# A change to a kernel

A Trainium2 kernel in Tile for eight cores. Each change is traced through the code before it is run; then its result is given, and at the end why.

## The inputs

From the reference program:

~~~python
kernel_name = 'mk_adj_preln_d4_adj_r2_86c03c'
~~~

The reference program's inputs, by name, type and shape, before any split over the cores:

~~~text
x: bfloat16 [4096, 64]
adj: bfloat16 [4096, 4096]
L0_gnn_t: bfloat16 [1]
L1_gnn_weight: bfloat16 [64, 64]
L2_gnn_W: bfloat16 [64, 64]
L2_gnn_b: bfloat16 [64]
L3_gnn_W_gat: bfloat16 [64, 64]
L3_gnn_a_gat: bfloat16 [128, 1]
L3_gnn_w_ih_e: bfloat16 [192, 128]
L3_gnn_w_hh_e: bfloat16 [192, 64]
L3_gnn_b_ih_e: bfloat16 [192]
L3_gnn_b_hh_e: bfloat16 [192]
L3_gnn_w_ih_n: bfloat16 [192, 64]
L3_gnn_w_hh_n: bfloat16 [192, 64]
L3_gnn_b_ih_n: bfloat16 [192]
L3_gnn_b_hh_n: bfloat16 [192]
~~~

## The kernel

This version passes the check below.

~~~python
import concourse.bass as bass
from concourse import mybir
BF = mybir.dt.bfloat16
F32 = mybir.dt.float32
ALU = mybir.AluOpType
ACT = mybir.ActivationFunctionType
EPS = 1e-5
NEG = -9.0e15
ABSENT = 3.0e38
def input_shard_spec():
    ax = ("core_a", "core_b", "hbm")
    return {"adj": (ax, None), "x": (ax, None)}
def kernel(tc, ins, outs):
    nc = tc.nc
    V, S, G, T = nc.vector, nc.scalar, nc.gpsimd, nc.tensor
    adj, x, out = ins["adj"], ins["x"], outs[0]
    with (
        tc.sbuf_pool(name="sb", bufs=1) as sb,
        tc.psum_pool(name="ps", bufs=1) as pp,
    ):
        def bank(i, shape, dt=F32, name="pk"):
            return pp.tile(shape, dt, name=name, tag=f"bank{i}")
        h0g = sb.tile([128, 8, 256], BF, name="h0g")
        h1g = sb.tile([128, 8, 256], BF, name="h1g")
        h2g = [sb.tile([128, 8, 128], BF, name=f"h2g{i}") for i in range(2)]
        h3g = [sb.tile([128, 8, 128], BF, name=f"h3g{i}") for i in range(2)]
        og = [sb.tile([64, 8, 256], BF, name=f"og{i}") for i in range(2)]
        E = mybir.EngineType
        with (
            tc.collective(
                replica_groups=[list(range(8))],
                shared_outs=[t[:] for t in (h0g, h1g, *h2g, *h3g, *og)],
                sems=8,
            ) as cc,
            tc.manual_schedule(engines={E.PE, E.DVE, E.Activation, E.Pool, E.SP}),
        ):
            _body(nc, tc, V, S, G, T, sb, bank, cc, ins, adj, x, out, h0g, h1g, h2g, h3g, og)
SYNC = mybir.DependencyInfo(mybir.DependencyClass.Sync, mybir.DependencyReason.DATA)
AX = mybir.AxisListType.X
EARLY = 7
PAIRS = ((2, 3), (4, 5), (1, 7), (2, 3), (4, 5), (7, 0))
ON_ACT = {(c, a) for c in (0, 1, 2, 5, 12) for a in range(2)} | {(15, 1)}
def _body(nc, tc, V, S, G, T, sb, bank, cc, ins, adj, x, out, h0g, h1g, h2g, h3g, og):
    lo, hi = slice(0, 64), slice(64, 128)
    x0 = sb.tile([128, 4, 64], BF, name="x0")
    nc.sync.dma_start(out=x0[:].rearrange("p (u v) f -> p u v f", u=2), in_=x[:, :].rearrange("(u p v) f -> p u v f", u=2, p=128))
    nat = [sb.tile([128, 8, 2, 512], BF, name=f"nat{i}") for i in range(2)]
    adj_v = adj[:, :].rearrange("(u p v) c -> u p v c", u=2, p=128)
    def load_chunk(i):
        hf, r = divmod(i, 8)
        return nc.sync.dma_start(out=nat[hf][:, r], in_=adj_v[hf, :, :, 512 * r : 512 * (r + 1)])
    w1 = sb.tile([128, 64], BF, name="w1")
    w2 = sb.tile([128, 64], BF, name="w2")
    b2 = sb.tile([128, 64], BF, name="b2")
    wg = sb.tile([128, 64], BF, name="wg")
    a12 = sb.tile([64, 2], BF, name="a12")
    wie = sb.tile([96, 2, 128], BF, name="wie")
    whe = sb.tile([96, 2, 64], BF, name="whe")
    win = sb.tile([96, 2, 64], BF, name="win")
    whn = sb.tile([96, 2, 64], BF, name="whn")
    bia = sb.tile([65, 4, 192], BF, name="bia")
    dg = sb.tile([128, 4], BF, name="dg")
    ident = sb.tile([128, 128], BF, name="ident")
    identf = sb.tile([128, 128], F32, name="identf")
    eps = sb.tile([128, 1], F32, name="eps")
    ones = sb.tile([128, 512], BF, name="ones")
    cols = sb.tile([128, 1], F32, name="cols")
    V.memset(ones[:], 1.0)
    eps100 = sb.tile([128, 1], F32, name="eps100")
    V.memset(eps[:], EPS)
    V.memset(eps100[:], 100.0 * EPS)
    V.memset(cols[:], 1.0)
    G.memset(identf[:], 1.0)
    G.affine_select(out=identf[:], in_=identf[:], compare_op=ALU.is_equal, fill=0.0, base=0, pattern=[[-1, 128]], channel_multiplier=1)
    G.tensor_copy(ident[:], identf[:])
    warm = bank(3, [128, 512], name="warm")
    for i in range(5):
        T.matmul(warm[:], lhsT=ones[:, 0:128], rhs=ones[:], start=True, stop=True)
    def load_twice(t, n):
        w = ins[n][:, :]
        nc.sync.dma_start(out=t[:], in_=bass.AP(w.tensor, w.offset, [[0, 2], [64, 64], [1, 64]]))
    for c in range(EARLY):
        load_chunk(c)
    load_twice(w1, "L1_gnn_weight")
    pid = nc.sync.partition_id()
    xc = sb.tile([128, 4, 64], F32, name="xc")
    mu = sb.tile([128, 4], F32, name="mu")
    def rows(hf):
        return slice(2 * hf, 2 * hf + 2)
    junk = [sb.tile([128, 2, 64], F32, name=f"junk{i}") for i in range(2)]
    class Norm:
        def __init__(self, tag, hf):
            self.hf = hf
            self.junk = junk[hf]
            self.ssq = sb.tile([128, 2], F32, name="ssq" + tag)
            self.sd = sb.tile([128, 2], F32, name="sd" + tag)
            self.rstd = sb.tile([128, 2], F32, name="rstd" + tag)
        def square(self, src):
            for j in range(2):
                m = 2 * self.hf + j
                V.scalar_tensor_tensor(out=self.junk[:, j, :], in0=src[:, m, :], scalar=1.0, in1=src[:, m, :], op0=ALU.mult, op1=ALU.mult, accum_out=self.ssq[:, j : j + 1])
        def square_act(self):
            for j in range(2):
                S.activation(out=self.junk[:, j, :], in_=xc[:, 2 * self.hf + j, :], func=ACT.Square, accum_out=self.ssq[:, j : j + 1])
        def root(self):
            S.activation(out=self.sd[:], in_=self.ssq[:], func=ACT.Sqrt, bias=eps[:], scale=1.0 / 64)
        def root_tenfold(self):
            S.activation(out=self.sd[:], in_=self.ssq[:], func=ACT.Sqrt, bias=eps100[:], scale=100.0 / 64)
        def invert(self):
            V.reciprocal(self.rstd[:], self.sd[:])
        def scale(self, dst, src=None):
            self.invert()
            return V.scalar_tensor_tensor(out=dst[:, rows(self.hf), :], in0=xc[:, rows(self.hf), :] if src is None else src, scalar=0.0, in1=self.rstd[:].unsqueeze(2).to_broadcast([128, 2, 64]), op0=ALU.max, op1=ALU.mult)
    def total(dst, src):
        V.tensor_reduce(out=dst, in_=src, axis=AX, op=ALU.add)
    def send(i, dst, src):
        inc = cc.remote_dma_broadcast_einops(dst, src, remote_sem=cc.sems[i], repeat="R p f -> S p R f")
        cc.wait_inc(cc.sems[i], inc, acquire=[dst])
    def flat(t, hf):
        return t[:, rows(hf), :].rearrange("p a b -> p (a b)")
    aT = [sb.tile([128, 8, 2, 512], BF, name=f"aT{i}") for i in range(2)]
    mP = [sb.tile([128, 8, 2, 512], BF, name=f"mP{i}") for i in range(2)]
    low = sb.tile([128, 32], F32, name="low")
    mX = sb.tile([128, 8, 2, 2, 512], BF, name="mX")
    jnk = mX[:, 7, 1].rearrange("p a c -> p (a c)")
    ALL = range(8)
    def pick(mat, r, t):
        return mat[:, r, t // 2, bass.ds(t % 2, 256, step=2)]
    def tiles(hg, rs):
        return [(r, t, hg[:, r, 64 * t : 64 * t + 64]) for r in rs for t in range(4)]
    def pieces(hg, pc):
        return [(r, 2 * pc + t2, hg[pc][:, r, 64 * t2 : 64 * t2 + 64]) for r in ALL for t2 in range(2)]
    def product(acc, mat, hs, first, last):
        n = len(hs)
        for i, (r, t, h) in enumerate(hs):
            g = i % 2
            T.matmul(acc[64 * g : 64 * g + 64, :], lhsT=h, rhs=pick(mat, r, t), start=first and i < 2, stop=last and i >= n - 2)
    pts = {}
    def transpose(c):
        hf, r = divmod(c, 8)
        pts[c] = [bank(PAIRS[c % 3 if c < 8 else 3 + (c - 8) % 3][a], [128, 2, 2, 64], name=f"pt{a}") for a in range(2)]
        src = nat[hf][:, r].bitcast(F32)
        for u in range(2):
            for j in range(2):
                for a in range(2):
                    h = slice(64 * a, 64 * a + 64)
                    T.transpose(pts[c][a][:, u, j, :], src[h, j, 128 * u : 128 * u + 128], identf[h, h])
    def evacuate(c, halves=(0, 1)):
        hf, r = divmod(c, 8)
        dst = aT[hf][:, r].rearrange("p u (j a c) -> p u j a c", j=2, a=2)
        for a in halves:
            src = pts[c][a][:].rearrange("p u j c -> p (u j c)").bitcast(BF).rearrange("p (u j c) -> p u j c", u=2, j=2)
            if (c, a) in ON_ACT:
                S.copy(dst[:, :, :, a, :], src)
            else:
                V.tensor_scalar(out=dst[:, :, :, a, :], in0=src, scalar1=1.0, scalar2=3.4e38, op0=ALU.mult, op1=ALU.min, accum_out=low[:, 2 * c + a : 2 * c + a + 1])
    def beat(i, n):
        w = bank(i, [128, 512], name="beat")
        for _ in range(n):
            T.matmul(w[:, 0:256], lhsT=ones[:, 0:128], rhs=ones[:, 0:256], start=True, stop=True)
    def lowest(c):
        hf, r = divmod(c, 8)
        V.tensor_scalar(out=jnk, in0=aT[hf][:, r].rearrange("p u c -> p (u c)"), scalar1=1.0, scalar2=3.4e38, op0=ALU.mult, op1=ALU.min, accum_out=low[:, 2 * c : 2 * c + 1])
    cS = sb.tile([128, 4, 4], F32, name="cS")
    G.memset(cS[:], 0.0)
    G.memset(low[:], 0.0)
    def signs(m, q, n=1):
        S.activation(out=mX[:, 0 : 2 * n, 0, 0, :], in_=nat[m // 2][:, 2 * q : 2 * q + 2 * n, m % 2, :], func=ACT.Sign, accum_out=cS[:, m, q : q + 1])
    def count_positives():
        V.tensor_scalar(out=jnk.rearrange("p (a c) -> p a c", a=2), in0=nat[0][:, 0:2, 0, :], scalar1=0.0, scalar2=0.0, op0=ALU.is_gt, op1=ALU.add, accum_out=cS[:, 0, 0:1])
    def mask(c, n=1):
        hf, r = divmod(c, 8)
        V.tensor_scalar(out=mP[hf][:, r : r + n], in0=aT[hf][:, r : r + n], scalar1=0.0, scalar2=None, op0=ALU.is_gt)
    def centered(e, w, name):
        wc = sb.tile([128, 65], BF, name=name)
        mn = sb.tile([128, 1], F32, name=name + "m")
        V.tensor_reduce(out=mn[:], in_=w[:], axis=AX, op=ALU.add)
        e.tensor_scalar(out=mn[:], in0=mn[:], scalar1=1.0 / 64, scalar2=None, op0=ALU.mult)
        e.tensor_scalar(out=wc[:, 0:64], in0=w[:], scalar1=mn[:], scalar2=None, op0=ALU.subtract)
        e.tensor_copy(wc[:, 64:65], mn[:])
        return wc
    class Dense:
        def __init__(self, tag, hf, yps, wc, dst, z):
            self.hf, self.yps, self.wc, self.dst = hf, yps, wc, dst
            self.z = z
            self.ys = sb.tile([128, 256], BF, name="ys" + tag)
            self.n = Norm(tag, hf)
        def copy(self):
            V.tensor_copy(self.ys[:], self.yps[:])
        def residual(self):
            for j in range(2):
                for i in range(2):
                    T.matmul(self.z[:, j, :], lhsT=ident[:], rhs=xs[i][:, 2 * self.hf + j, :], start=i + j == 0, stop=False)
        def multiply(self):
            for j in range(2):
                T.matmul(self.z[:, j, :], lhsT=self.ys[:, 128 * j : 128 * j + 128], rhs=self.wc[:], start=False, stop=j == 1)
        def square(self):
            for j in range(2):
                S.activation(out=self.n.junk[:, j, :], in_=self.z[:, j, 0:64], func=ACT.Square, accum_out=self.n.ssq[:, j : j + 1])
        def finish(self):
            self.n.root()
            self.n.scale(self.dst, self.z[:, :, 0:64])
        def means(self):
            sl = rows(self.hf)
            V.tensor_tensor(out=mu[:, sl], in0=mu[:, sl], in1=self.z[:, :, 64], op=ALU.add)
    xs = [sb.tile([128, 4, 65], BF, name=f"xs{i}") for i in range(2)]
    for t in xs:
        G.memset(t[:, :, 64:65], 0.0)
    def split():
        G.tensor_copy(xs[0][:, :, 0:64], xc[:])
        G.tensor_tensor(out=xs[1][:, :, 0:64], in0=xc[:], in1=xs[0][:, :, 0:64], op=ALU.subtract)
    h0 = sb.tile([128, 4, 64], BF, name="h0")
    h1 = sb.tile([128, 4, 64], BF, name="h1")
    h2 = sb.tile([128, 4, 64], BF, name="h2")
    h3 = sb.tile([128, 4, 64], BF, name="h3")
    nx = sb.tile([128, 4, 64], F32, name="nx")
    xt = sb.tile([128, 4, 64], F32, name="xt")
    re = sb.tile([128, 4, 64], F32, name="re")
    t0 = sb.tile([128, 4], F32, name="t0")
    t1 = sb.tile([128, 4], F32, name="t1")
    n0 = [Norm(f"0{hf}", hf) for hf in range(2)]
    n1 = [Norm(f"1{hf}", hf) for hf in range(2)]
    def center(dst, src, tot):
        V.scalar_tensor_tensor(out=dst, in0=tot.unsqueeze(2).to_broadcast([128, 2, 64]), scalar=1.0 / 64, in1=src, op0=ALU.mult, op1=ALU.subtract)
    def rectify(hf):
        V.tensor_scalar(out=re[:, rows(hf), :], in0=nx[:, rows(hf), :], scalar1=-1.0, scalar2=0.0, op0=ALU.mult, op1=ALU.max)
    def descend(hf):
        for m in range(2 * hf, 2 * hf + 2):
            V.scalar_tensor_tensor(out=xt[:, m, :], in0=re[:, m, :], scalar=n0[hf].rstd[:, m % 2 : m % 2 + 1], in1=nx[:, m, :], op0=ALU.mult, op1=ALU.add, accum_out=t1[:, m : m + 1])
    hd = sb.tile([128, 4, 2, 64], BF, name="hd")
    lo2, hi2 = rows(0), rows(1)
    for sl in (lo2, hi2):
        total(t0[:, sl], x0[:, sl, :])
    for sl in (lo2, hi2):
        center(nx[:, sl, :], x0[:, sl, :], t0[:, sl])
    for hf in range(2):
        n0[hf].square(nx)
        n0[hf].root_tenfold()
    rectify(0)
    n0[0].invert()
    rectify(1)
    descend(0)
    n0[1].invert()
    center(xc[:, lo2, :], xt[:, lo2, :], t1[:, lo2])
    descend(1)
    n1[0].square(xc)
    center(xc[:, hi2, :], xt[:, hi2, :], t1[:, hi2])
    n1[1].square(xc)
    beat(6, 2)
    transpose(0)
    evacuate(0)
    beat(6, 1)
    transpose(1)
    evacuate(1, [0])
    beat(6, 3)
    n1[0].root()
    n1[1].root()
    n1[0].scale(h1)
    last = n1[1].scale(h1)
    evacuate(1, [1])
    send(0, h1g[:], h1[:].rearrange("p a b -> p (a b)"))
    late = [load_chunk(c) for c in range(EARLY, 16)]
    tc.add_manual_dep(late[0].ins, last.ins.name, SYNC, reason="the all-gather of h1 goes ahead of the rest of adj")
    load_twice(w2, "L2_gnn_W")
    nc.sync.dma_start(out=b2[:], in_=ins["L2_gnn_b"][:].partition_broadcast(128))
    nc.sync.dma_start(out=wie[:], in_=ins["L3_gnn_w_ih_e"][:, :].rearrange("(g r) k -> r g k", r=96))
    with nc.allow_non_contiguous_dma(reason="diagonal"):
        for u in range(2):
            base = adj[:, :].flatten()[bass.ds(pid * 512 + u * 256 * 4097, 255 * 4097 + 1)]
            diag = bass.AP(base.tensor, base.offset, [[2 * 4097, 128], [4097, 2]], runtime_checks=base.runtime_checks)
            nc.sync.dma_start(out=dg[:, 2 * u : 2 * u + 2], in_=diag)
    for i, n in enumerate(("b_ih_e", "b_hh_e", "b_ih_n", "b_hh_n")):
        nc.sync.dma_start(out=bia[64:65, i, :], in_=ins["L3_gnn_" + n][:].unsqueeze(0))
    load_twice(wg, "L3_gnn_W_gat")
    for t, n in ((whe, "w_hh_e"), (win, "w_ih_n"), (whn, "w_hh_n")):
        nc.sync.dma_start(out=t[:], in_=ins["L3_gnn_" + n][:, :].rearrange("(g r) k -> r g k", r=96))
    with nc.allow_non_contiguous_dma(reason="column vectors"):
        nc.sync.dma_start(out=a12[:], in_=ins["L3_gnn_a_gat"][:, :].rearrange("(i k) o -> k (i o)", i=2))
    y1 = [bank(hf, [128, 256], name=f"y1{hf}") for hf in range(2)]
    y0 = bank(7, [128, 256], name="y00")
    def layer0(r, hf, acc):
        product(acc, aT[hf], tiles(h0g, [r]), r == 0, r == 7)
    def layer1(r, hf):
        product(y1[hf], aT[hf], tiles(h1g, [r]), r == 0, r == 7)
    aM = sb.tile([128, 512], F32, name="aM")
    gM = sb.tile([128, 4, 192], BF, name="gM")
    cN = sb.tile([128, 4], F32, name="cN")
    h3T = sb.tile([65, 512], BF, name="h3T")
    rH = sb.tile([65, 2, 256], BF, name="rH")
    for c in (2, 3, 4, 5, 6):
        transpose(c)
        evacuate(c)
        if c < 6:
            beat(6, 3 if c < 4 else 2)
    count_positives()
    for hf in range(2):
        V.scalar_tensor_tensor(out=h0[:, rows(hf), :], in0=re[:, rows(hf), :], scalar=10.0, in1=n0[hf].rstd[:].unsqueeze(2).to_broadcast([128, 2, 64]), op0=ALU.mult, op1=ALU.mult)
    for d in range(2):
        G.tensor_copy(hd[:, :, d, :], h0[:])
    h0T = sb.tile([128, 512], BF, name="h0T")
    split()
    V.tensor_tensor(out=mu[:], in0=t0[:], in1=t1[:], op=ALU.subtract)
    V.tensor_scalar(out=mu[:], in0=mu[:], scalar1=1.0 / 64, scalar2=1.0, op0=ALU.mult, op1=ALU.add)
    w1c = centered(G, w1, "w1c")
    for t in (aM[:], gM[:], cN[:], rH[:, :, 128:192]):
        G.memset(t, 0.0)
    G.memset(h3T[64:65, :], 1.0)
    d1 = [Dense("20", 0, y1[0], w1c, h2, bank(6, [128, 2, 65], name="z10")), None]
    signs(0, 2)
    signs(0, 3)
    signs(1, 0)
    for r in range(5):
        layer1(r, 0)
    transpose(7)
    evacuate(7)
    layer1(5, 0)
    layer1(6, 0)
    transpose(8)
    evacuate(8)
    pd0 = bank(7, [128, 512], BF, name="pd0")
    for m in range(4):
        T.transpose(pd0[:, 128 * m : 128 * m + 128], hd[:, m].rearrange("p d k -> p (d k)"), ident[:])
    S.copy(h0T[:], pd0[:])
    layer1(7, 0)
    transpose(9)
    d1[0].copy()
    evacuate(9)
    d1[0].residual()
    layer1(0, 1)
    d1[0].multiply()
    d1[0].square()
    d1[0].n.root()
    transpose(10)
    evacuate(10)
    transpose(11)
    d1[0].n.scale(d1[0].dst, d1[0].z[:, :, 0:64])
    send(1, h2g[0][:], flat(h2, 0))
    send(7, h0g[:], h0[:].rearrange("p a b -> p (a b)"))
    evacuate(11)
    signs(1, 1)
    layer1(1, 1)
    transpose(12)
    evacuate(12)
    layer1(2, 1)
    transpose(13)
    evacuate(13)
    signs(1, 2)
    layer1(3, 1)
    transpose(14)
    evacuate(14)
    layer1(4, 1)
    transpose(15)
    evacuate(15)
    signs(1, 3)
    for r in (5, 6, 7):
        layer1(r, 1)
    w2c = centered(G, w2, "w2c")
    bm = sb.tile([128, 1], F32, name="bm")
    bc = sb.tile([128, 64], F32, name="bc")
    V.tensor_reduce(out=bm[:], in_=b2[:], axis=AX, op=ALU.add)
    G.tensor_scalar(out=bm[:], in0=bm[:], scalar1=1.0 / 64, scalar2=None, op0=ALU.mult)
    G.tensor_scalar(out=bc[:], in0=b2[:], scalar1=bm[:], scalar2=None, op0=ALU.subtract)
    dgf = sb.tile([128, 4], F32, name="dgf")
    dS = [sb.tile([128, 4], F32, name=f"dS{i}") for i in range(4)]
    d2 = sb.tile([128, 4], F32, name="d2")
    G.tensor_copy(dgf[:], dg[:])
    G.tensor_scalar(out=dS[0][:], in0=dgf[:], scalar1=0.0, scalar2=-1.0, op0=ALU.is_gt, op1=ALU.mult)
    G.tensor_scalar(out=dS[1][:], in0=dgf[:], scalar1=-1.0, scalar2=None, op0=ALU.mult)
    G.tensor_scalar(out=dS[2][:], in0=dgf[:], scalar1=0.0, scalar2=-1.0, op0=ALU.is_lt, op1=ALU.mult)
    G.tensor_scalar(out=dS[3][:], in0=dgf[:], scalar1=0.0, scalar2=-1.0, op0=ALU.min, op1=ALU.mult)
    G.tensor_scalar(out=d2[:], in0=dgf[:], scalar1=0.5, scalar2=None, op0=ALU.mult)
    dI = sb.tile([128, 4, 4, 128], BF, name="dI")
    def diag_matrix(i, e):
        for m in range(4):
            e.tensor_scalar(out=dI[:, i, m, :], in0=ident[:], scalar1=dS[i][:, m : m + 1], scalar2=None, op0=ALU.mult)
    wid = sb.tile([96, 2, 2, 2, 64], BF, name="wid")
    for d in range(2):
        G.tensor_copy(wid[:, :, :, d, :], wie[:].rearrange("p g (i k) -> p g i k", i=2))
    d1[1] = Dense("21", 1, y1[1], w1c, h2, bank(2, [128, 2, 65], name="z11"))
    d1[1].copy()
    y2 = [bank((0, 3)[hf], [128, 256], name=f"y2{hf}") for hf in range(2)]
    product(y2[0], aT[0], pieces(h2g, 0)[:8], True, False)
    d1[1].residual()
    mask(0)
    mask(1)
    d1[1].multiply()
    d1[1].square()
    mask(2)
    d1[1].finish()
    send(2, h2g[1][:], flat(h2, 1))
    for d in d1:
        V.tensor_tensor(out=xc[:, rows(d.hf), :], in0=d.z[:, :, 0:64], in1=bc[:].unsqueeze(1).to_broadcast([128, 2, 64]), op=ALU.add)
    split()
    for d in d1:
        d.means()
    diag_matrix(0, G)
    for i in range(2):
        G.tensor_tensor(out=rH[64:65, i, 0:128], in0=bia[64:65, 2 * i, 0:128], in1=bia[64:65, 2 * i + 1, 0:128], op=ALU.add)
        G.tensor_copy(rH[64:65, i, 128:192], bia[64:65, 2 * i, 128:192])
        G.tensor_scalar(out=rH[64:65, i, 192:256], in0=bia[64:65, 2 * i + 1, 128:192], scalar1=0.5, scalar2=None, op0=ALU.mult)
    d2_ = [Dense(f"3{hf}", hf, y2[hf], w2c, h3, bank((5, 1)[hf], [128, 2, 65], name=f"z2{hf}")) for hf in range(2)]
    product(y2[0], aT[0], pieces(h2g, 0)[8:], False, False)
    product(y2[1], aT[1], pieces(h2g, 0), True, False)
    signs(2, 0, 4)
    signs(0, 1)
    for r in range(8):
        layer0(r, 0, y0)
    lowest(2)
    lowest(5)
    lowest(0)
    lowest(1)
    y0h = sb.tile([128, 512], BF, name="y0h")
    V.tensor_tensor(out=y0h[:, 0:256], in0=y0[:], in1=h0T[:, 0:256], op=ALU.mult)
    lowest(12)
    fl = sb.tile([128, 2], F32, name="fl")
    V.tensor_reduce(out=fl[:, 0:1], in_=low[:], axis=AX, op=ALU.min)
    V.tensor_scalar(out=fl[:, 1:2], in0=fl[:, 0:1], scalar1=0.0, scalar2=None, op0=ALU.is_lt)
    cnt = sb.tile([128, 4, 3], F32, name="cnt")
    cT = sb.tile([128, 4, 3], F32, name="cT")
    lim = sb.tile([128, 4, 3], F32, name="lim")
    ev3 = sb.tile([128, 4, 3], F32, name="ev3")
    def count(e, hf):
        sl = rows(hf)
        e.tensor_tensor(out=cT[:, sl, 0], in0=cN[:, sl], in1=dS[0][:, sl], op=ALU.add)
        e.tensor_tensor(out=cnt[:, sl, 1], in0=cN[:, sl], in1=dS[2][:, sl], op=ALU.add)
        e.tensor_tensor(out=cT[:, sl, 1], in0=cT[:, sl, 0], in1=cnt[:, sl, 1], op=ALU.add)
        e.tensor_scalar(out=cT[:, sl, 1], in0=cT[:, sl, 1], scalar1=-1.0, scalar2=4096.0, op0=ALU.mult, op1=ALU.add)
        e.tensor_tensor(out=cT[:, sl, 2], in0=cS[:, sl, 0], in1=cS[:, sl, 1], op=ALU.add)
        e.tensor_tensor(out=cT[:, sl, 2], in0=cT[:, sl, 2], in1=cS[:, sl, 2], op=ALU.add)
        e.tensor_tensor(out=cT[:, sl, 2], in0=cT[:, sl, 2], in1=cS[:, sl, 3], op=ALU.add)
        e.tensor_tensor(out=cnt[:, sl, 0], in0=cT[:, sl, 0], in1=cT[:, sl, 2], op=ALU.add)
        e.tensor_tensor(out=cnt[:, sl, 2], in0=cT[:, sl, 1], in1=cT[:, sl, 2], op=ALU.subtract)
        e.tensor_scalar(out=lim[:, sl], in0=cnt[:, sl], scalar1=0.0, scalar2=0.5, op0=ALU.is_gt, op1=ALU.subtract)
        e.tensor_scalar(out=lim[:, sl], in0=lim[:, sl], scalar1=ABSENT, scalar2=2.0, op0=ALU.mult, op1=ALU.mult)
        e.tensor_scalar(out=ev3[:, sl, 2], in0=lim[:, sl, 2], scalar1=NEG, scalar2=None, op0=ALU.min)
    rP = sb.tile([128, 194], BF, name="rP")
    wcat = sb.tile([128, 192], BF, name="wcat")
    winT = sb.tile([64, 192], BF, name="winT")
    wgT = sb.tile([64, 128], BF, name="wgT")
    signs(3, 0)
    y0 = bank(7, [128, 256], name="y01")
    product(y2[0], aT[0], pieces(h2g, 1), False, True)
    d2_[0].copy()
    mask(3, 4)
    d2_[0].residual()
    product(y2[1], aT[1], pieces(h2g, 1)[:8], False, False)
    d2_[0].multiply()
    d2_[0].square()
    product(y2[1], aT[1], pieces(h2g, 1)[8:], False, True)
    d2_[1].copy()
    d2_[0].finish()
    send(3, h3g[0][:], flat(h3, 0))
    d2_[1].residual()
    layer0(0, 1, y0)
    d2_[1].multiply()
    mask(7)
    d2_[1].square()
    d2_[1].finish()
    send(4, h3g[1][:], flat(h3, 1))
    pf = bank(0, [1, 1], name="pf")
    T.matmul(pf[:], lhsT=fl[:, 1:2], rhs=cols[:, 0:1], start=True, stop=True)
    flag = sb.tile([1, 1], mybir.dt.int32, name="flag")
    V.tensor_copy(flag[:], pf[:])
    pw2 = bank(6, [64, 4, 192], BF, name="pw2")
    for i, w in enumerate((win, whe, whn)):
        for g in range(2):
            T.transpose(pw2[:, i, 96 * g : 96 * g + 96], w[:, g, :], ident[0:96, 0:96])
    T.transpose(pw2[:, 3, 0:128], wg[:], ident[:])
    pw1 = bank(4, [128, 2, 192], BF, name="pw1")
    for i in range(2):
        for g in range(2):
            T.transpose(pw1[:, i, 96 * g : 96 * g + 96], wid[:, g, i].rearrange("p d k -> p (d k)"), ident[0:96, 0:96])
    S.copy(winT[:], pw2[:, 0, :])
    S.copy(wgT[:], pw2[:, 3, 0:128])
    S.copy(rP[:, 0:192], pw1[:, 0, :])
    S.copy(rH[0:64, :, 0:128], pw2[:, 1:3, 0:128])
    S.mul(rH[0:64, :, 192:256], pw2[:, 1:3, 128:192], 0.5)
    layer0(1, 1, y0)
    layer0(2, 1, y0)
    pth = bank(3, [64, 512], BF, name="pth")
    def turn(hf):
        for m in range(2 * hf, 2 * hf + 2):
            T.transpose(pth[:, 128 * m : 128 * m + 128], h3[:, m, :], ident[:])
        S.copy(h3T[0:64, 256 * hf : 256 * hf + 256], pth[:, 256 * hf : 256 * hf + 256])
    turn(0)
    for d in d2_:
        d.means()
    mask(8, 4)
    count(G, 0)
    d2h = sb.tile([128, 4, 64], F32, name="d2h")
    G.tensor_tensor(out=d2h[:], in0=h3[:], in1=d2[:].unsqueeze(2).to_broadcast([128, 4, 64]), op=ALU.mult)
    diag_matrix(1, G)
    for r in range(3, 7):
        layer0(r, 1, y0)
    pw3 = bank(4, [128, 194], name="pw3")
    T.matmul(pw3[:, 0:192], lhsT=wgT[:], rhs=winT[:], start=True, stop=True)
    T.matmul(pw3[:, 192:194], lhsT=wgT[:], rhs=a12[:], start=True, stop=True)
    S.copy(rP[:, 192:194], pw3[:, 192:194])
    S.copy(wcat[:], pw3[:, 0:192])
    turn(1)
    layer0(7, 1, y0)
    gE = [None, None]
    gN = [None, None]
    def gates_of_h3(g, i, hf):
        for j in range(2):
            T.matmul(g[:, j, :], lhsT=h3T[:, 256 * hf + 128 * j : 256 * hf + 128 * j + 128], rhs=rH[:, i, :], start=j == 0, stop=False)
    signs(3, 1, 3)
    count(G, 1)
    V.tensor_tensor(out=y0h[:, 256:512], in0=y0[:], in1=h0T[:, 256:512], op=ALU.mult)
    for d in d2_:
        V.tensor_copy(xc[:, rows(d.hf), :], d.z[:, :, 0:64])
    mask(12, 4)
    tiny = sb.tile([1, 1], F32, name="tiny")
    S.activation(out=tiny[:], in_=eps[0:1, :], func=ACT.Tanh)
    xres = sb.tile([128, 4, 64], F32, name="xres")
    neg = nc.values_load(flag[:], min_val=0, max_val=128)
    with tc.If(neg > 0):
        every = pieces(h3g, 0) + pieces(h3g, 1)
        def wide(r, t):
            return mX[:, r, t // 2, :, bass.ds(t % 2, 256, step=2)]
        for m in range(4):
            V.tensor_scalar(out=mX[:, 0:4].rearrange("p a b c d -> p (a b c d)")[:, 0:4096].rearrange("p (a c) -> p a c", a=8), in0=nat[m // 2][:, :, m % 2, :], scalar1=0.0, scalar2=0.0, op0=ALU.is_lt, op1=ALU.add, accum_out=cN[:, m : m + 1])
        cX = sb.tile([128, 1], F32, name="cX")
        V.tensor_scalar(out=mX[:, 0, 0], in0=nat[0][:, 0:2, 0, :], scalar1=0.0, scalar2=0.0, op0=ALU.is_lt, op1=ALU.add, accum_out=cX[:])
        V.tensor_tensor(out=cS[:, 0, 0:1], in0=cS[:, 0, 0:1], in1=cX[:], op=ALU.subtract)
        for i in (2, 3):
            diag_matrix(i, V)
        for hf in range(2):
            for v in range(2):
                src, dst = aT[hf][:, :, :, bass.ds(v, 256, step=2)], mX[:, :, :, hf, bass.ds(v, 256, step=2)]
                if v == 0:
                    V.tensor_scalar(out=dst, in0=src, scalar1=0.0, scalar2=None, op0=ALU.is_lt)
                else:
                    V.scalar_tensor_tensor(out=dst, in0=src, scalar=0.0, in1=mP[hf][:, :, :, bass.ds(v, 256, step=2)], op0=ALU.is_lt, op1=ALU.subtract)
        accM = bank(5, [128, 512], name="accM")
        for i, (r, t, h) in enumerate(every):
            T.matmul(accM[64:128, :], lhsT=h, rhs=wide(r, t), start=i == 0, stop=False)
        for m in range(4):
            T.matmul(accM[64:128, 128 * m : 128 * m + 128], lhsT=h3[:, m, :], rhs=dI[:, 2, m, :], start=False, stop=m == 3)
        V.tensor_copy(aM[64:128, :], accM[64:128, :])
        accQ = [None, None]
        for hf in range(2):
            accQ[hf] = bank(5, [64, 256], name=f"accQ{hf}")
            odd = [e for e in every if e[1] % 2]
            for i, (r, t, h) in enumerate(odd):
                T.matmul(accQ[hf][:], lhsT=h, rhs=pick(mP[hf], r, t), start=i == 0, stop=i == len(odd) - 1)
            V.tensor_copy(aM[0:64, 256 * hf : 256 * hf + 256], accQ[hf][:])
        for hf in range(2):
            V.tensor_scalar(out=mX[:, :, :, hf, :], in0=aT[hf][:], scalar1=0.0, scalar2=None, op0=ALU.min)
        accN = bank(5, [64, 512], name="accN")
        for i, (r, t, h) in enumerate(every):
            T.matmul(accN[:], lhsT=h, rhs=wide(r, t), start=i == 0, stop=False)
        for m in range(4):
            T.matmul(accN[:, 128 * m : 128 * m + 128], lhsT=h3[:, m, :], rhs=dI[:, 3, m, :], start=False, stop=m == 3)
        ntS = sb.tile([64, 512], BF, name="ntS")
        V.tensor_copy(ntS[:], accN[:])
        for m in range(4):
            accG = bank(5, [128, 192], name="accG")
            T.matmul(accG[:], lhsT=ntS[:, 128 * m : 128 * m + 128], rhs=wcat[0:64, :], start=True, stop=True)
            V.tensor_copy(gM[:, m, :], accG[:])
        pw4 = bank(5, [128, 194], BF, name="pw4")
        for g in range(2):
            T.transpose(pw4[:, 96 * g : 96 * g + 96], wid[:, g, 1].rearrange("p d k -> p (d k)"), ident[0:96, 0:96])
        V.tensor_copy(rP[64:128, 0:192], pw4[64:128, 0:192])
        sw = sb.tile([128, 2], BF, name="sw")
        V.tensor_copy(sw[64:128, :], rP[64:128, 192:194])
        V.tensor_copy(rP[64:128, 192:193], sw[64:128, 1:2])
        V.tensor_copy(rP[64:128, 193:194], sw[64:128, 0:1])
        count(V, 0)
        count(V, 1)
    aP = [bank(hf, [128, 256], name=f"aP{hf}") for hf in range(2)]
    aA = [bank(2 + hf, [128, 256], name=f"aA{hf}") for hf in range(2)]
    pS = [sb.tile([128, 256], BF, name=f"pS{hf}") for hf in range(2)]
    uS = [sb.tile([128, 256], BF, name=f"uS{hf}") for hf in range(2)]
    mx = sb.tile([128, 4], F32, name="mx")
    zz = sb.tile([128, 4, 3], F32, name="zz")
    zs = sb.tile([128, 4], F32, name="zs")
    pq = sb.tile([128, 4, 2], F32, name="pq")
    pd = sb.tile([128, 2, 4, 128], BF, name="pd")
    pB = sb.tile([128, 512], F32, name="pB")
    def first(acc, mat, i, hf):
        product(acc[hf], mat[hf], pieces(h3g, 0)[:8], True, False)
        for j in range(2):
            m = 2 * hf + j
            T.matmul(acc[hf][0:64, 128 * j : 128 * j + 128], lhsT=h3[:, m, :], rhs=dI[:, i, m, :], start=False, stop=False)
    def first_rest(acc, mat, hf):
        product(acc[hf], mat[hf], pieces(h3g, 0)[8:], False, False)
    def second(acc, mat, hf):
        product(acc[hf], mat[hf], pieces(h3g, 1), False, True)
    def positives(hf):
        V.tensor_tensor(out=pS[hf][:], in0=aP[hf][:], in1=aM[:, 256 * hf : 256 * hf + 256], op=ALU.add)
    def edge_gates(hf):
        for j in range(2):
            T.matmul(gE[hf][:, j, 0:192], lhsT=pS[hf][:, 128 * j : 128 * j + 128], rhs=rP[:, 0:192], start=False, stop=j == 1)
    def node_negatives(hf):
        for j in range(2):
            T.matmul(gN[hf][:, j, 0:192], lhsT=pd[:, 1, 2 * hf + j, :], rhs=gM[:, 2 * hf + j, :], start=False, stop=False)
    def node_support(hf):
        for j in range(2):
            T.matmul(gN[hf][:, j, 0:192], lhsT=uS[hf][:, 128 * j : 128 * j + 128], rhs=wcat[:], start=False, stop=j == 1)
    esb = sb.tile([128, 4, 2], F32, name="esb")
    def scores(hf):
        pe = bank(hf, [128, 2, 2], name="pe")
        for j in range(2):
            T.matmul(pe[:, j, :], lhsT=pS[hf][:, 128 * j : 128 * j + 128], rhs=rP[:, 192:194], start=True, stop=True)
        sl = rows(hf)
        e, e2 = ev3[:, sl, :], ev3[:, sl, 0:2]
        V.tensor_copy(esb[:, sl, :], pe[:])
        V.scalar_tensor_tensor(out=e2, in0=esb[:, sl, :], scalar=0.2, in1=esb[:, sl, :], op0=ALU.mult, op1=ALU.max)
        V.tensor_tensor(out=e2, in0=e2, in1=lim[:, sl, 0:2], op=ALU.min)
        V.tensor_reduce(out=mx[:, sl], in_=e, axis=AX, op=ALU.max)
        V.tensor_tensor(out=e, in0=e, in1=mx[:, sl].unsqueeze(2).to_broadcast([128, 2, 3]), op=ALU.subtract)
        S.activation(out=e, in_=e, func=ACT.Exp)
    def soften(hf):
        sl = rows(hf)
        V.tensor_tensor(out=zz[:, sl, :], in0=ev3[:, sl, :], in1=cnt[:, sl, :], op=ALU.mult)
        V.tensor_reduce(out=zs[:, sl], in_=zz[:, sl, :], axis=AX, op=ALU.add)
        V.reciprocal(zs[:, sl], zs[:, sl])
        V.tensor_tensor(out=pq[:, sl, :], in0=ev3[:, sl, 0:2], in1=zs[:, sl].unsqueeze(2).to_broadcast([128, 2, 2]), op=ALU.mult)
        V.tensor_scalar(out=pd[:, 0, 2 * hf, :], in0=ident[:], scalar1=pq[:, 2 * hf, 0:1], scalar2=None, op0=ALU.mult)
        S.activation(out=pd[:, 0, 2 * hf + 1, :], in_=ident[:], func=ACT.Copy, scale=pq[:, 2 * hf + 1, 0:1])
    def negate(hf):
        sl = rows(hf)
        V.tensor_tensor(out=pq[:, sl, 1], in0=pq[:, sl, 1], in1=pq[:, sl, 0], op=ALU.subtract)
        for m in range(2 * hf, 2 * hf + 2):
            S.activation(out=pd[:, 1, m, :], in_=ident[:], func=ACT.Copy, scale=pq[:, m, 1:2])
    def spread(hf):
        pb = bank(hf, [128, 256], name="pb")
        T.matmul(pb[:], lhsT=ones[:, 0:128], rhs=pd[:, 0, rows(hf)].rearrange("p m c -> p (m c)"), start=True, stop=True)
        S.copy(pB[:, 256 * hf : 256 * hf + 256], pb[:])
    def weigh(hf, j=0, n=2):
        sl = slice(128 * j, 128 * j + 128 * n)
        V.tensor_tensor(out=uS[hf][:, sl], in0=aA[hf][:, sl], in1=pB[:, 256 * hf : 256 * hf + 256][:, sl], op=ALU.mult)
    class Cell:
        def __init__(self, g, hf, acc, tag):
            self.g, self.sl, self.acc = g, rows(hf), acc
            self.nn, self.za, self.zb = (sb.tile([128, 2, 64], F32, name=n + tag) for n in ("nn", "za", "zb"))
            self.rz = sb.tile([128, 2, 128], F32, name="rz" + tag)
            self.tr, self.tz = self.rz[:, :, 0:64], self.rz[:, :, 64:128]
        def gates(self, j=slice(0, 2)):
            S.activation(out=self.rz[:, j], in_=self.g[:, j, 0:128], func=ACT.Tanh, scale=0.5)
        def new(self, j=slice(0, 2)):
            V.scalar_tensor_tensor(out=self.nn[:, j], in0=self.tr[:, j], scalar=1.0, in1=self.g[:, j, 192:256], op0=ALU.add, op1=ALU.mult)
            V.tensor_tensor(out=self.nn[:, j], in0=self.nn[:, j], in1=self.g[:, j, 128:192], op=ALU.add)
        def tanh(self, j=slice(0, 2)):
            S.activation(out=self.nn[:, j], in_=self.nn[:, j], func=ACT.Tanh)
        def keep(self, e):
            e.tensor_tensor(out=self.zb[:], in0=self.tz, in1=d2h[:, self.sl, :], op=ALU.mult)
            e.tensor_tensor(out=self.zb[:], in0=self.zb[:], in1=xres[:, self.sl, :], op=ALU.add)
        def update(self):
            V.scalar_tensor_tensor(out=self.za[:], in0=self.tz, scalar=1.0, in1=d2[:, self.sl].unsqueeze(2).to_broadcast([128, 2, 64]), op0=ALU.subtract, op1=ALU.mult)
        def final(self, e, j=slice(0, 2)):
            e.tensor_tensor(out=self.nn[:, j], in0=self.nn[:, j], in1=self.za[:, j], op=ALU.mult)
            e.tensor_tensor(out=self.acc[:, j], in0=self.zb[:, j], in1=self.nn[:, j], op=ALU.subtract)
    ob = sb.tile([128, 4, 64], BF, name="ob")
    out_v = out[:, :].rearrange("(r u q t) f -> u q r (t f)", r=8, u=2, q=64)
    def deliver(hf):
        inc = 0
        for a in range(2):
            inc += cc.remote_dma_broadcast_einops(
                og[hf][:, :, 128 * a : 128 * a + 128],
                ob[bass.ds(a, 64, step=2), rows(hf), :].rearrange("p a b -> p (a b)"),
                remote_sem=cc.sems[5 + hf],
                repeat="R p f -> S p R f",
            )
        cc.wait_inc(cc.sems[5 + hf], inc, acquire=[og[hf][:]])
    first(aP, mP, 0, 0)
    first_rest(aP, mP, 0)
    second(aP, mP, 0)
    positives(0)
    ps0 = bank(5, [128, 4], name="ps0")
    for m in range(4):
        T.matmul(ps0[:, m : m + 1], lhsT=y0h[:, 128 * m : 128 * m + 128], rhs=ones[:, 0:1], start=True, stop=True)
    gE[0] = bank(4, [128, 2, 256], name="gE0")
    gates_of_h3(gE[0], 0, 0)
    gN[0] = bank(6, [128, 2, 256], name="gN0")
    gates_of_h3(gN[0], 1, 0)
    V.tensor_scalar(out=mu[:], in0=mu[:], scalar1=bm[:], scalar2=None, op0=ALU.add)
    V.scalar_tensor_tensor(out=mu[:], in0=ps0[:], scalar=-0.01, in1=mu[:], op0=ALU.mult, op1=ALU.add)
    scores(0)
    edge_gates(0)
    ce = [Cell(gE[0], 0, xres[:, lo2, :], "e0"), None]
    cn = [Cell(gN[0], 0, ob[:, lo2, :], "n0"), None]
    ce[0].gates()
    V.tensor_tensor(out=xres[:], in0=xc[:], in1=mu[:].unsqueeze(2).to_broadcast([128, 4, 64]), op=ALU.add)
    first(aP, mP, 0, 1)
    first_rest(aP, mP, 1)
    second(aP, mP, 1)
    soften(0)
    positives(1)
    V.scalar_tensor_tensor(out=xres[:], in0=d2h[:], scalar=2.0, in1=xres[:], op0=ALU.mult, op1=ALU.add)
    gE[1] = bank(5, [128, 2, 256], name="gE1")
    gN[1] = bank(7, [128, 2, 256], name="gN1")
    ce[1] = Cell(gE[1], 1, xres[:, hi2, :], "e1")
    cn[1] = Cell(gN[1], 1, ob[:, hi2, :], "n1")
    gates_of_h3(gE[1], 0, 1)
    gates_of_h3(gN[1], 1, 1)
    scores(1)
    edge_gates(1)
    first(aA, aT, 1, 0)
    first_rest(aA, aT, 0)
    spread(0)
    negate(0)
    ce[0].new()
    ce[0].tanh()
    ce[0].update()
    ce[0].keep(G)
    ce[1].gates()
    soften(1)
    second(aA, aT, 0)
    weigh(0)
    negate(1)
    ce[1].new()
    ce[1].tanh()
    ce[1].update()
    ce[0].final(G)
    ce[1].keep(G)
    first(aA, aT, 1, 1)
    first_rest(aA, aT, 1)
    spread(1)
    node_negatives(0)
    node_support(0)
    node_negatives(1)
    cn[0].gates()
    cn[0].keep(G)
    ce[1].final(G)
    second(aA, aT, 1)
    cn[0].new()
    cn[0].tanh()
    cn[0].update()
    weigh(1)
    node_support(1)
    cn[0].final(V)
    deliver(0)
    cn[1].gates()
    cn[1].new()
    cn[1].tanh()
    cn[1].update()
    cn[1].keep(G)
    cn[1].final(V)
    deliver(1)
    for hf in range(2):
        nc.sync.dma_start(out=out_v[hf], in_=og[hf][:])
~~~

## The check

Each version is built for the chip and then run in the instruction-level simulator with its race detector on. The run must end, and the outputs must be finite and agree with the reference within bounds. A version can fail by a data race, a semaphore race, a deadlock, NaN or inf, wrong values, a read of memory that it has not written, or a refusal by the build. The simulator fills memory that was never written with NaN and refuses most reads of bytes that still belong to an earlier tile. Tile gives a tile its slot at its first write; tiles of one tag take their slots in the order in which the code first writes them, while other ready work may be reordered; a deadlock over slots is found when the kernel is built.

## Change 1, to the kernel above

~~~diff
--- before.py
+++ after.py
@@ -158,9 +158,8 @@
         w = bank(i, [128, 512], name="beat")
         for _ in range(n):
             T.matmul(w[:, 0:256], lhsT=ones[:, 0:128], rhs=ones[:, 0:256], start=True, stop=True)
-    def lowest(c):
-        hf, r = divmod(c, 8)
-        V.tensor_scalar(out=jnk, in0=aT[hf][:, r].rearrange("p u c -> p (u c)"), scalar1=1.0, scalar2=3.4e38, op0=ALU.mult, op1=ALU.min, accum_out=low[:, 2 * c : 2 * c + 1])
+    def lowest(c, src):
+        V.tensor_scalar(out=jnk, in0=src, scalar1=1.0, scalar2=3.4e38, op0=ALU.mult, op1=ALU.min, accum_out=low[:, 2 * c : 2 * c + 1])
     cS = sb.tile([128, 4, 4], F32, name="cS")
     G.memset(cS[:], 0.0)
     G.memset(low[:], 0.0)
@@ -292,6 +291,12 @@
         evacuate(c)
         if c < 6:
             beat(6, 3 if c < 4 else 2)
+    least = sb.tile([128, 1024], BF, name="least")
+    def least_of(a, b):
+        G.tensor_tensor(out=least[:], in0=a, in1=b, op=ALU.min)
+    def chunk(c):
+        return aT[c // 8][:, c % 8].rearrange("p u c -> p (u c)")
+    least_of(chunk(0), chunk(1))
     count_positives()
     for hf in range(2):
         V.scalar_tensor_tensor(out=h0[:, rows(hf), :], in0=re[:, rows(hf), :], scalar=10.0, in1=n0[hf].rstd[:].unsqueeze(2).to_broadcast([128, 2, 64]), op0=ALU.mult, op1=ALU.mult)
@@ -305,6 +310,7 @@
     for t in (aM[:], gM[:], cN[:], rH[:, :, 128:192]):
         G.memset(t, 0.0)
     G.memset(h3T[64:65, :], 1.0)
+    least_of(least[:], chunk(2))
     d1 = [Dense("20", 0, y1[0], w1c, h2, bank(6, [128, 2, 65], name="z10")), None]
     signs(0, 2)
     signs(0, 3)
@@ -405,13 +411,11 @@
     signs(0, 1)
     for r in range(8):
         layer0(r, 0, y0)
-    lowest(2)
-    lowest(5)
-    lowest(0)
-    lowest(1)
+    lowest(5, chunk(5))
+    lowest(0, least[:])
     y0h = sb.tile([128, 512], BF, name="y0h")
     V.tensor_tensor(out=y0h[:, 0:256], in0=y0[:], in1=h0T[:, 0:256], op=ALU.mult)
-    lowest(12)
+    lowest(12, chunk(12))
     fl = sb.tile([128, 2], F32, name="fl")
     V.tensor_reduce(out=fl[:, 0:1], in_=low[:], axis=AX, op=ALU.min)
     V.tensor_scalar(out=fl[:, 1:2], in0=fl[:, 0:1], scalar1=0.0, scalar2=None, op0=ALU.is_lt)
@@ -437,7 +441,6 @@
     wcat = sb.tile([128, 192], BF, name="wcat")
     winT = sb.tile([64, 192], BF, name="winT")
     wgT = sb.tile([64, 128], BF, name="wgT")
-    signs(3, 0)
     y0 = bank(7, [128, 256], name="y01")
     product(y2[0], aT[0], pieces(h2g, 1), False, True)
     d2_[0].copy()
@@ -497,6 +500,7 @@
     T.matmul(pw3[:, 192:194], lhsT=wgT[:], rhs=a12[:], start=True, stop=True)
     S.copy(rP[:, 192:194], pw3[:, 192:194])
     S.copy(wcat[:], pw3[:, 0:192])
+    signs(3, 0, 2)
     turn(1)
     layer0(7, 1, y0)
     gE = [None, None]
@@ -504,7 +508,7 @@
     def gates_of_h3(g, i, hf):
         for j in range(2):
             T.matmul(g[:, j, :], lhsT=h3T[:, 256 * hf + 128 * j : 256 * hf + 128 * j + 128], rhs=rH[:, i, :], start=j == 0, stop=False)
-    signs(3, 1, 3)
+    signs(3, 2, 2)
     count(G, 1)
     V.tensor_tensor(out=y0h[:, 256:512], in0=y0[:], in1=h0T[:, 256:512], op=ALU.mult)
     for d in d2_:
~~~

### Trace

1. Hunks in order.
   - `lowest(c)` becomes `lowest(c, src)`. It still writes `jnk` and `low[:, 2c]`.
   - A new SBUF tile `least` [128, 1024] BF appears, with `least_of` on Pool and `chunk(c)` as a flat view of `aT`. `least_of(chunk(0), chunk(1))` sits after the evacuations of chunks 2 to 6.
   - `least_of(least[:], chunk(2))` follows the memset of `h3T[64:65]`.
   - The four calls `lowest(2)`, `(5)`, `(0)`, `(1)` become `lowest(5, chunk(5))` and `lowest(0, least[:])`; `lowest(12)` takes its source explicitly.
   - `signs(3, 0)` leaves its place before `y01`.
   - `signs(3, 0, 2)` is placed before `turn(1)`.
   - `signs(3, 1, 3)` becomes `signs(3, 2, 2)`.
   - No PSUM bank, semaphore or pool tag of the old tiles changes.

2. Shapes of the minimum. `aT[0][:, 0]` is [128, 2, 512], adjacent in memory, so `"p u c -> p (u c)"` gives 1024. `least` is 1024 wide. `jnk` is `mX[:, 7, 1]`, 2 × 512 = 1024. With `src = least[:]` the widths of `out=jnk` and `in0` match. `chunk(5)` is `aT[0][:, 5]` and `chunk(12)` is `aT[1][:, 4]`, exactly what `divmod` gave before.

3. Who writes the sources? `ON_ACT` holds both halves of chunks 0, 1, 2, 5, 12, so those go out by `S.copy(dst[:, :, :, a, :], src)`. Chunk 0: `evacuate(0)`. Chunk 1: `evacuate(1, [0])`, then `evacuate(1, [1])`. Chunk 2 is the first trip of `for c in (2, 3, 4, 5, 6)`. All precede the first `least_of` in the code. A half covers j, one a, and all 128 columns; two halves cover all 1024 elements. Nothing later rewrites `aT`, so no stale value can be picked up.

4. Does the flag keep its meaning? Before, columns 0, 2 and 4 of `low` held the minima of chunks 0, 1, 2. Now column 0 gets min over `least`, that is min(c0, c1, c2) per partition after the second call. Columns 2 and 4 keep the 0.0 of `G.memset(low[:], 0.0)`. `fl[:, 0:1]` is the min over 32 columns, then `is_lt` 0; a zero column cannot raise the flag or hide a negative. Per partition the result equals the old one. Minimum of bf16 values rounds nothing.

5. Is the Pool operation legal? Both inputs and the output are bf16 SBUF tiles starting at partition 0; no PSUM is named. `G.tensor_tensor` and `ALU.min` on Pool both occur already, the latter in `dS[3]`; the Trainium skill does not list the minimum for that pairing. A minimum is no accumulation, so a low-precision check has nothing to catch.

6. In-place call: `out=least[:]`, `in0=least[:]`, same position element by element. On GPSIMD consecutive instructions are no barrier between Q7 cores, according to the Trainium skill's GPSIMD page, but core k owns partitions 16k to 16k+15 in both calls, so each reads only its own output. Tile also records the read-after-write on `least`.

7. Cross-engine order. The first `least_of` reads ACT's writes to `aT`; `lowest(0, least[:])` on DVE reads Pool's write to `least`. Both are ordinary tile accesses, from which Tile produces the waits. Could the Pool queue stall for ever? The first call waits for chunks 0 and 1 on ACT, which need PE transposes, DMA loads and the ACT and DVE work written ahead of them, none of it dependent on later Pool work (`identf` and `ident` come earlier). The `hd` copies merely start later, and PE's `pd0` waits a little longer. No cycle closes.

8. Space, in bytes per partition with 32-byte rounding. `nat`, `aT`, `mP`, `mX`: 4 × 32768 = 131072. Shared `h0g`, `h1g`, `h2g`, `h3g`, `og`: 4096 + 4096 + 4096 + 4096 + 8192 = 24576. Together 155648.
   - Inputs, weights and constants through `eps100`: 5792. `xc`, `mu`, `junk`: 2080. Eight `Norm`s: 768. `low`, `cS`: 192. The `centered` tiles: 384. `ys`: 2048. `xs`: 1088. Subtotal 12352.
   - `h0`..`h3` 2048, `nx xt re` 3072, `t0 t1` 64, `hd` 1024, `aM` 2048, `gM` 1536, `cN` 32, `h3T`, `rH`, `h0T` 3072. Subtotal 25248.
   - `bm` through `d2` 480, `dI` 4096, `wid` 1024, `y0h` 1024, count tiles with `fl` 288, `rP` to `wgT` 1440, `flag` 32, `d2h` 1024, `tiny` 32, `xres` 1024. Subtotal 35712.
   - `cX`, `ntS`, `sw` 1088, `pS uS` 2048, `mx` to `pq` 160, `pd` 2048, `pB` 2048, `esb` 32, cells 4 × 2560 = 10240, `ob` 512. Subtotal 53888.
   - Sum 209536; with `least` 2048 it is 211584. The skill's SBUF page gives about 208 KiB usable, 212992. 1408 bytes remain, thin but positive; any small builder constants are not printed.

9. `signs` counts. Row m = 3 formerly read ranks 0:2 (n=1) and 2:8 (q=1, n=3). Now q=0, n=2 reads `nat[1][:, 0:4, 1, :]` into `cS[:, 3, 0]`, and q=2, n=2 reads 4:8 into `cS[:, 3, 2]`. Together ranks 0 to 7 once. Columns 1 and 3 stay 0 from the memset, and `count` adds all four. Output `mX[:, 0:4, 0, 0, :]` is [128, 4, 512], equal to the input.

10. Are the readers after it? `count(G, 0)` reads rows 0 and 1 only; `count(G, 1)` follows `signs(3, 2, 2)`. The scratch `mX[:, 0:4, 0, 0]` does not meet `jnk` at rank 7, and the `If` body rewrites `mX` afterwards. On ACT the moved call sits between `S.copy(wcat[:], ...)` and the copy of `turn(1)`; it depends on loaded `nat` and on earlier writes of `mX` and `cS`, so it delays that copy and blocks nothing.

11. Weighing. No race, stale read or wrong count emerged. The riskiest new access is DVE's read of `least` after two Pool writes, closed by the tile dependency on `least`; the next risk is the 1408-byte margin. The forecast is that the version passes, with a build refusal over space as the main alternative.

Verdict before the run: it passes the check (chance of passing: 85 in 100).

### Result

The version was refused by the build.

~~~text
AssertionError: tensor_tensor on nc.gpsimd: min with in0 dt.bfloat16, in1 dt.bfloat16 and out dt.bfloat16 has no Pool-engine datapath: with a floating-point out the Pool engine runs only pow, or add, subtract and mult on floating-point inputs (neuron-cc: NCC_IBIR766 "the Pool engine only supports pow/add/subtract/mult for float TensorTensor", or NCC_IXCG966 / NCC_IXCG083 when in0 is a 32- or 64-bit integer); use nc.vector.tensor_tensor
~~~

## Why change 1 failed

Another version passed the same check. Against the failing version (the hunks that bear on the fault; 3 others are left out):

~~~diff
--- before.py
+++ after.py
@@ -158,8 +158,9 @@
         w = bank(i, [128, 512], name="beat")
         for _ in range(n):
             T.matmul(w[:, 0:256], lhsT=ones[:, 0:128], rhs=ones[:, 0:256], start=True, stop=True)
-    def lowest(c, src):
-        V.tensor_scalar(out=jnk, in0=src, scalar1=1.0, scalar2=3.4e38, op0=ALU.mult, op1=ALU.min, accum_out=low[:, 2 * c : 2 * c + 1])
+    def lowest(c):
+        hf, r = divmod(c, 8)
+        V.tensor_scalar(out=jnk, in0=aT[hf][:, r].rearrange("p u c -> p (u c)"), scalar1=1.0, scalar2=3.4e38, op0=ALU.mult, op1=ALU.min, accum_out=low[:, 2 * c : 2 * c + 1])
     cS = sb.tile([128, 4, 4], F32, name="cS")
     G.memset(cS[:], 0.0)
     G.memset(low[:], 0.0)
@@ -291,12 +292,6 @@
         evacuate(c)
         if c < 6:
             beat(6, 3 if c < 4 else 2)
-    least = sb.tile([128, 1024], BF, name="least")
-    def least_of(a, b):
-        G.tensor_tensor(out=least[:], in0=a, in1=b, op=ALU.min)
-    def chunk(c):
-        return aT[c // 8][:, c % 8].rearrange("p u c -> p (u c)")
-    least_of(chunk(0), chunk(1))
     count_positives()
     for hf in range(2):
         V.scalar_tensor_tensor(out=h0[:, rows(hf), :], in0=re[:, rows(hf), :], scalar=10.0, in1=n0[hf].rstd[:].unsqueeze(2).to_broadcast([128, 2, 64]), op0=ALU.mult, op1=ALU.mult)
@@ -310,7 +305,6 @@
     for t in (aM[:], gM[:], cN[:], rH[:, :, 128:192]):
         G.memset(t, 0.0)
     G.memset(h3T[64:65, :], 1.0)
-    least_of(least[:], chunk(2))
     d1 = [Dense("20", 0, y1[0], w1c, h2, bank(6, [128, 2, 65], name="z10")), None]
     signs(0, 2)
     signs(0, 3)
@@ -411,14 +405,12 @@
     signs(0, 1)
     for r in range(8):
         layer0(r, 0, y0)
-    lowest(5, chunk(5))
-    lowest(0, least[:])
+    lowest(2)
+    lowest(5)
+    lowest(0)
+    lowest(1)
     y0h = sb.tile([128, 512], BF, name="y0h")
-    V.tensor_tensor(out=y0h[:, 0:256], in0=y0[:], in1=h0T[:, 0:256], op=ALU.mult)
-    lowest(12, chunk(12))
     fl = sb.tile([128, 2], F32, name="fl")
-    V.tensor_reduce(out=fl[:, 0:1], in_=low[:], axis=AX, op=ALU.min)
-    V.tensor_scalar(out=fl[:, 1:2], in0=fl[:, 0:1], scalar1=0.0, scalar2=None, op0=ALU.is_lt)
     cnt = sb.tile([128, 4, 3], F32, name="cnt")
     cT = sb.tile([128, 4, 3], F32, name="cT")
     lim = sb.tile([128, 4, 3], F32, name="lim")
~~~

The change adds a running minimum on Pool: `G.tensor_tensor(out=least[:], in0=a, in1=b, op=ALU.min)`. Here `a` and `b` are chunks of `aT`, or `least` itself. All three operands are BF.

The assertion names exactly that combination: min with bfloat16 inputs and a bfloat16 output has no Pool datapath. With a floating-point output, it says, Pool runs only pow, or add, subtract and mult on floating-point inputs.

`least_of` is the only `G.tensor_tensor` in the printed kernel with a minimum. The first call, `least_of(chunk(0), chunk(1))`, is met before `least_of(least[:], chunk(2))`, so it is likely the one that asserts. The rule comes from the message.

The repair deletes `least`, `least_of`, `chunk` and both calls. It goes back to `lowest(2)`, `lowest(5)`, `lowest(0)` and `lowest(1)`. These take each chunk's minimum on Vector through `V.tensor_scalar` with `accum_out`. That removes the illegal instruction, so it cures the fault and does not merely silence the check. The last hunk also takes out the product into `y0h[:, 0:256]`, `lowest(12, chunk(12))` and the two lines that fill `fl`; what takes their place is not among the lines printed.

On a chip. The build refuses this version, so no program exists and nothing reaches a chip.

The trace in hindsight. Step 5 went wrong. It accepted the operation because "`G.tensor_tensor` and `ALU.min` on Pool both occur already, the latter in `dS[3]`". Those are two different instruction forms. The `dS[3]` line is `G.tensor_scalar(... op0=ALU.min ...)`, while every other printed `G.tensor_tensor` uses add, subtract or mult, as in `split()`, `count(G, 0)`, `d2h`, `keep(G)`, `final(G)`. `count` and `scores` take their minimum by `e.tensor_scalar` or on V. No line paired the minimum with a Pool tensor-tensor. The step even wrote that "the Trainium skill does not list the minimum for that pairing", yet closed it as legal. The print shows the pairing to be new; the refusal itself rests on a rule of the builder.

Step 11 went wrong with it: it forecast a pass and named space as the main way to a build refusal, while the refusal came over the instruction that step 5 had let through. Step 8's sum recounts, tile by tile, to 211584 bytes with `least`. The margin of 1408 bytes is against the skill's approximate 208 KiB, and the result does not report space. The `signs` recount in step 9 holds: ranks 0 to 3 and 4 to 7, once each.

To carry over. When a change moves work to Pool, check the exact triple of instruction form, operation and dtype: by the message, a Pool `tensor_tensor` with a floating-point output takes only pow, add, subtract or mult, so a minimum seen in a `tensor_scalar` proves nothing for it.
